# A change to a kernel

A Trainium2 kernel in Tile for eight cores. Each change is traced through the code before it is run; then its result is given, and at the end why.

## The inputs

From the reference program:

~~~python
kernel_name = 'mk_hybrid_d1_jaxref_r8_e7793c'
~~~

The reference program's inputs, by name, type and shape, before any split over the cores:

~~~text
L0_attn_a_x: bfloat16 [16, 512, 128]
L0_attn_a_Wqk: bfloat16 [128, 256]
L0_attn_a_bqk: bfloat16 [256]
L0_attn_a_Wv: bfloat16 [128, 128]
L0_attn_a_bv: bfloat16 [128]
L0_attn_a_Wn: bfloat16 [128, 16]
L0_attn_a_bn: bfloat16 [16]
L0_attn_a_Wo: bfloat16 [128, 128]
L0_attn_a_bo: bfloat16 [128]
L0_attn_b_wq: bfloat16 [128, 128]
L0_attn_b_bq: bfloat16 [128]
L0_attn_b_wk: bfloat16 [128, 128]
L0_attn_b_bk: bfloat16 [128]
L0_attn_b_wv: bfloat16 [128, 128]
L0_attn_b_bv: bfloat16 [128]
L0_attn_b_wo: bfloat16 [128, 128]
L0_attn_b_bo: bfloat16 [128]
L0_ffn_router_w: bfloat16 [128, 16]
L0_ffn_gate_w: bfloat16 [16, 128, 128]
L0_ffn_up_w: bfloat16 [16, 128, 128]
L0_ffn_down_w: bfloat16 [16, 128, 128]
~~~

## The kernel

This version passes the check below.

~~~python
import numpy as np
import concourse.bass as bass
import concourse.tile as tile
from concourse import mybir
from concourse.libnrt import (
    PhysicalAddress,
    get_dma_mask_from_physical,
    logical_to_physical_core_id,
)
from concourse.kernels.custom_comms.operand import DstId, remote_transfer
F32 = mybir.dt.float32
F16 = mybir.dt.float16
BF = mybir.dt.bfloat16
U32 = mybir.dt.uint32
A = mybir.AluOpType
AF = mybir.ActivationFunctionType
AX = mybir.AxisListType
GROUPS = [list(range(8))]
EPS = 1e-5
CAP = 1280.0
HOLD = (0, 6)
NB, NT, D, E, H = 2, 4, 128, 16, 16
SCALE = float(1.0 / np.sqrt(np.float32(8.0)))
def input_shard_spec():
    return {"L0_attn_a_x": (("core_a", "core_b", "hbm"), None, None)}
def _consts():
    p = np.arange(128)
    c16, c32 = {}, {}
    c16["tri"] = (p[:, None] < p[None, :]).astype(np.float32)
    c16["ones"] = np.ones((128, 128), np.float32)
    c16["amask"] = ((p % 64)[:, None] <= np.arange(64)[None, :]).astype(np.float32)
    c16["bd"] = (p[:, None] // 8 == p[None, :] // 8).astype(np.float32)
    r = np.arange(96)
    c16["bm"] = ((p // 8)[:, None] == (r // 6)[None, :]).astype(np.float32)
    c16["bms"] = c16["bm"] / 16
    c16["sx"] = np.full((128, 1), 1 / 16, np.float32)
    c16["id"] = np.eye(128, dtype=np.float32)
    c32["id"] = np.eye(128, dtype=np.float32)
    c32["pm"] = np.stack([((p // 8) % 4 == j) for j in range(4)], 1).astype(np.float32)
    c32["it"] = (p[:, None] + 128 * np.arange(4)[None, :]).astype(np.float32)
    c32["i16"] = np.tile(np.arange(16, dtype=np.float32)[None], (128, 1))
    return c16, c32
def _pack(d, dtype):
    off, cur, parts = {}, 0, []
    for k, v in d.items():
        off[k] = (cur, v.shape[1])
        cur += v.shape[1]
        parts.append(v)
    return np.concatenate(parts, 1).astype(dtype), off
def kernel(tc, ins, outs):
    nc = tc.nc
    I = {k[3:]: v for k, v in ins.items()}
    out = outs[0]
    V, S, G, T = nc.vector, nc.scalar, nc.gpsimd, nc.tensor
    n16, o16 = _pack(_consts()[0], np.float16)
    n32, o32 = _pack(_consts()[1], np.float32)
    d16 = nc.inline_tensor(n16, name="cst16")
    d32 = nc.inline_tensor(n32, name="cst32")
    lt = nc.inline_tensor((np.arange(8)[None, :] < np.arange(8)[:, None]).astype(np.float32), name="ltab")
    from contextlib import ExitStack, nullcontext
    with ExitStack() as es:
        cp = es.enter_context(tc.sbuf_pool(name="cp", bufs=1))
        wk = es.enter_context(tc.sbuf_pool(name="wk", bufs=2))
        ps = es.enter_context(tc.psum_pool(name="ps", bufs=1))
        dr = es.enter_context(tc.tile_pool(name="dr", bufs=1, space=bass.MemoryType.DRAM))
        def two(shape, dtype=F32, name="two"):
            return ps.tile(shape, dtype, name=name, tag="two", bufs=3)
        def one(shape, dtype=F32, name="one"):
            return ps.tile(shape, dtype, name=name, tag="one", bufs=2)
        X = [cp.tile([128, NT, D], F32, name=f"X{b}") for b in range(NB)]
        xb = [cp.tile([128, NT, D], BF, name=f"xb{b}") for b in range(NB)]
        for b in range(NB):
            nc.sync.dma_start(out=xb[b][:], in_=I["attn_a_x"][b].rearrange("(p c) d -> p c d", c=NT))
        c16 = cp.tile([128, n16.shape[1]], F16, name="c16")
        c32 = cp.tile([128, n32.shape[1]], F32, name="c32")
        nc.scalar.dma_start(out=c16[:], in_=d16[:, :])
        nc.scalar.dma_start(out=c32[:], in_=d32[:, :])
        def C16(k):
            o, n = o16[k]
            return c16[:, o:o + n]
        def C32(k):
            o, n = o32[k]
            return c32[:, o:o + n]
        def load(key, shape, src, eng):
            t = cp.tile(shape, BF, name="w_" + key)
            eng.dma_start(out=t[:], in_=src)
            return t
        Wqk = load("Wqk", [128, 256], I["attn_a_Wqk"][:, :], nc.scalar)
        Wn = load("Wn", [128, 16], I["attn_a_Wn"][:, :], nc.scalar)
        Wv = load("Wv", [128, 128], I["attn_a_Wv"][:, :], nc.scalar)
        rows = cp.tile([1, 784], BF, name="rows")
        ro, cur = {}, 0
        for k in ["attn_a_bqk", "attn_a_bn", "attn_b_bq", "attn_b_bk", "attn_b_bv", "attn_b_bo"]:
            ro[k] = (cur, I[k].shape[0])
            cur += I[k].shape[0]
        def row(k, lo=0, n=None):
            o, m = ro[k]
            return rows[:, o + lo:o + lo + (n or m)]
        def rowload(k):
            nc.sync.dma_start(out=row(k), in_=I[k][:].rearrange("(o n) -> o n", o=1))
        for k in ["attn_a_bqk", "attn_a_bn"]:
            rowload(k)
        bkv = cp.tile([128, 2, 128], BF, name="bkv")
        boa = cp.tile([128, 128], BF, name="boa")
        nc.sync.dma_start(out=bkv[:, 0, :], in_=I["attn_a_bqk"][128:256].partition_broadcast(128))
        nc.sync.dma_start(out=bkv[:, 1, :], in_=I["attn_a_bv"][:].partition_broadcast(128))
        nc.sync.dma_start(out=boa[:], in_=I["attn_a_bo"][:].partition_broadcast(128))
        Wo = load("Wo", [128, 128], I["attn_a_Wo"][:, :], nc.sync)
        wb4 = [load(k, [128, 128], I["attn_b_" + k][:, :], nc.sync) for k in ["wq", "wk", "wv", "wo"]]
        Rw = load("rw", [128, 16], I["ffn_router_w"][:, :], nc.sync)
        for k in ["attn_b_bq", "attn_b_bk", "attn_b_bv", "attn_b_bo"]:
            rowload(k)
        Wg = load("wg", [128, E, 128], I["ffn_gate_w"].rearrange("e d h -> d e h"), nc.sync)
        Wu = load("wu", [128, E, 128], I["ffn_up_w"].rearrange("e d h -> d e h"), nc.sync)
        Wd = load("wd", [128, E, 128], I["ffn_down_w"].rearrange("e d h -> d e h"), nc.sync)
        pid = nc.sync.partition_id()
        ltm = cp.tile([1, 8], F32, name="ltm")
        nc.sync.dma_start(out=ltm[:], in_=lt[bass.ds(pid, 1), :])
        onesb = cp.tile([1, 128], BF, name="onesb")
        V.memset(onesb[:], 1.0)
        zz = cp.tile([128, 512], F16, name="zz")
        V.memset(zz[:], 0.0)
        def warm(n):
            zp = one([128, 512], name="zp")
            for _ in range(n):
                T.matmul(zp[:], lhsT=zz[:, 0:128], rhs=zz[:], start=True, stop=True)
        warm(18)
        mh = cp.tile([128, 4], F32, name="mh")
        V.memset(mh[:], -0.5)
        idb = cp.tile([128, 128], BF, name="idb")
        V.tensor_copy(out=idb[:], in_=C16("id"))
        Wnr = cp.tile([128, 16, 8], BF, name="Wnr")
        V.tensor_copy(out=Wnr[:], in_=Wn[:].unsqueeze(2).to_broadcast([128, 16, 8]))
        bnr = cp.tile([1, 16, 8], BF, name="bnr")
        V.tensor_copy(out=bnr[:], in_=row("attn_a_bn").unsqueeze(2).to_broadcast([1, 16, 8]))
        bc = cp.tile([128, 8], F32, name="bc")
        def bias_cols(lo, cols):
            p = one([128, 8], name="bcp")
            for i, c in enumerate(cols):
                T.matmul(p[:, i:i + 1], lhsT=c, rhs=onesb[:, 0:1], start=True, stop=True)
            V.tensor_copy(out=bc[:, lo:lo + len(cols)], in_=p[:, 0:len(cols)])
        WbT = cp.tile([128, 4, 128], BF, name="WbT")
        Rwc = cp.tile([128, 16], F32, name="Rwc")
        ltk = cp.tile([1, 8, 128], F16, name="ltk")
        def early_setup():
            bias_cols(0, [row("attn_a_bqk", 0, 128), row("attn_a_bqk", 128, 128), bnr[:].rearrange("o a b -> o (a b)")])
            V.tensor_scalar(out=bc[:, 5:6], in0=bc[:, 2:3], scalar1=-1.0, scalar2=None, op0=A.mult)
        def late_setup():
            pm = one([128, 16], name="rwm")
            T.matmul(pm[:], lhsT=C16("ones"), rhs=Rw[:], start=True, stop=True)
            V.tensor_copy(out=Rwc[:], in_=Rw[:])
            V.scalar_tensor_tensor(out=Rwc[:], in0=pm[:], scalar=-1.0 / D, in1=Rwc[:], op0=A.mult, op1=A.add)
            bias_cols(3, [row("attn_b_bq"), row("attn_b_bk")])
            wtp = one([128, 4, 128], BF, name="wtp")
            for i in range(4):
                T.transpose(wtp[:, i, :], wb4[i][:], idb[:])
            S.copy(out=WbT[:], in_=wtp[:])
        vpad = []
        def pads():
            for b in range(NB):
                vpad.append([wk.tile([128, 2, NT, 128], F16, name=f"vpad{b}{q}", tag="h", bufs=18) for q in range(2)])
                for q in range(2):
                    G.memset(vpad[b][q][:].rearrange("p a b c -> p (a b c)"), 0.0)
        def bias(bank, r):
            T.matmul(bank, lhsT=onesb[:], rhs=r.unsqueeze(1).to_broadcast([1, NT, 128]), start=True, stop=False,
                     skip_group_check=True)
        def norm(b, nat=False, src=None):
            rs, nm = yield from norm1(b, src)
            return (yield from norm2(b, rs, nm, nat, src))
        pow_mark, xn_mark, x_mark = {}, {}, {}
        def norm1(b, src=None):
            st = wk.tile([128, NT, 6], F32, name="st")
            mv = wk.tile([128, NT, 2], F32, name="mv")
            for i in range(NT):
                V.bn_stats(out=st[:, i, :], in_=(src or X[b])[:, i, :])
            for i in range(NT):
                V.bn_aggr(out=mv[:, i, :], in_=st[:, i, :])
            yield
            rs = wk.tile([128, NT], F32, name="rs")
            V.tensor_scalar(out=rs[:], in0=mv[:, :, 1], scalar1=EPS, scalar2=None, op0=A.add)
            pow_mark[b] = G.tensor_tensor(out=rs[:], in0=rs[:], in1=mh[:], op=A.pow)
            nm = wk.tile([128, NT], F32, name="nmr")
            V.scalar_tensor_tensor(out=nm[:], in0=mv[:, :, 0], scalar=-1.0, in1=rs[:], op0=A.mult, op1=A.mult)
            return rs, nm
        def norm2(b, rs, nm, nat=False, src=None):
            xn = wk.tile([128, NT, D], F16, name="xn")
            for i in range(NT):
                if i < 2:
                    S.activation(out=xn[:, i, :], in_=(src or X[b])[:, i, :], func=AF.Identity, scale=rs[:, i:i + 1],
                                 bias=nm[:, i:i + 1])
                else:
                    xn_mark[b] = V.tensor_scalar(out=xn[:, i, :], in0=(src or X[b])[:, i, :], scalar1=rs[:, i:i + 1],
                                                 scalar2=nm[:, i:i + 1], op0=A.mult, op1=A.add)
            yield
            tp = one([128, NT, D], F16, name="tp")
            for i in range(NT):
                T.transpose(tp[:, i, :], xn[:, i, :], C16("id"))
            xT = wk.tile([128, NT * D], F16, name="xT", bufs=4)
            if nat:
                S.copy(out=xT[:].rearrange("d (p i) -> d i p", i=NT), in_=tp[:])
            else:
                S.copy(out=xT[:], in_=tp[:].rearrange("p a b -> p (a b)"))
            return xT
        def attn_a(b):
            xT = yield from norm(b, True, xb[b])
            warm(2)
            pa = two([128, 2, 512], name="pa")
            T.matmul(pa[:, 0, :], lhsT=Wnr[:].rearrange("p a b -> p (a b)"), rhs=xT[:], start=True, stop=True)
            T.matmul(pa[:, 1, :], lhsT=Wqk[:, 0:128], rhs=xT[:], start=True, stop=True)
            en = wk.tile([128, 512], F32, name="en", tag="f32a")
            S.activation(out=en[:], in_=pa[:, 0, :], func=AF.Exp, scale=-1.0, bias=bc[:, 5:6])
            qT = wk.tile([128, 512], F16, name="qTa")
            V.scalar_tensor_tensor(out=qT[:], in0=pa[:, 1, :], scalar=bc[:, 0:1], in1=en[:], op0=A.add, op1=A.mult)
            yield
            pk = one([128, 512], name="pk")
            T.matmul(pk[:], lhsT=Wqk[:, 128:256], rhs=xT[:], start=True, stop=True)
            warm(3)
            kT = wk.tile([128, 512], F16, name="kTa")
            S.activation(out=kT[:], in_=pk[:], func=AF.Identity, bias=bc[:, 1:2])
            qTm = wk.tile([128, 4, 512], F16, name="qTm", tag="qTm")
            for j in range(4):
                V.tensor_scalar(out=qTm[:, j, :], in0=qT[:], scalar1=C32("pm")[:, j:j + 1], scalar2=None, op0=A.mult)
            yield
            sm = {}
            def scores(gp, cpi):
                sp = two([128, 2, 2, 4, 64], name="sp")
                for c in range(2):
                    ch = cpi * 2 + c
                    for sub in range(2):
                        t0 = ch * 128 + sub * 64
                        for gg in range(2):
                            g = gp * 2 + gg
                            T.matmul(sp[sub * 64:sub * 64 + 64, gg, c, :, :],
                                     lhsT=kT[32 * g:32 * g + 32, t0:t0 + 64],
                                     rhs=qTm[32 * g:32 * g + 32, :, t0:t0 + 64], start=True, stop=True)
                m = sm[gp, cpi] = wk.tile([128, 2, 2, 4, 64], F16, name="sm", tag="h", bufs=18)
                mask = C16("amask").unsqueeze(1).to_broadcast([128, 16, 64])
                if gp == 0:
                    S.copy(out=m[:], in_=sp[:])
                    mv = m[:].rearrange("p a b j t -> p (a b j) t")
                    G.tensor_tensor(out=mv, in0=mv, in1=mask, op=A.mult)
                else:
                    V.tensor_tensor(out=m[:], in0=sp[:], in1=mask, op=A.mult)
            scores(0, 0)
            yield
            scores(0, 1)
            yield
            pkv = two([128, 2, NT, 128], name="pkv")
            for i in range(NT):
                xi = xT[:, i * 128:(i + 1) * 128]
                T.matmul(pkv[:, 0, i, :], lhsT=xi, rhs=Wqk[:, 128:256], start=True, stop=True)
                T.matmul(pkv[:, 1, i, :], lhsT=xi, rhs=Wv[:], start=True, stop=True)
            kv = wk.tile([128, 2, NT, 128], F16, name="kv", tag="kv")
            V.tensor_tensor(out=kv[:], in0=pkv[:], in1=bkv[:].unsqueeze(2).to_broadcast([128, 2, NT, 128]), op=A.add)
            vv = kv[:, 1].rearrange("p c (g j d) -> p c g j d", g=4, j=4)
            vp = vpad[b]
            for j in range(4):
                V.tensor_copy(out=vp[j // 2][:, j % 2].rearrange("p c (g j d) -> p c g j d", g=4, j=4)[:, :, :, j, :],
                              in_=vv[:, :, :, j, :])
            yield
            scores(1, 0)
            yield
            stt = wk.tile([128, 8, 128], F16, name="stt")
            V.memset(stt[:, 0, :], 0.0)
            stp = two([128, 8, 128], name="stp")
            for n in range(1, 8):
                full, half = n // 2, n % 2
                items = [(i, 0, 128) for i in range(full)] + ([(full, 0, 64)] if half else [])
                for q, (i, lo, hi) in enumerate(items):
                    T.matmul(stp[:, n, :], lhsT=kv[lo:hi, 0, i, :], rhs=kv[lo:hi, 1, i, :],
                             start=(q == 0), stop=(q == len(items) - 1))
            V.tensor_tensor(out=stt[:, 1:8, :], in0=stp[:, 1:8, :], in1=C16("bd").unsqueeze(1).to_broadcast([128, 7, 128]),
                            op=A.mult)
            G.tensor_tensor(out=X[b][:], in0=xb[b][:], in1=boa[:].unsqueeze(1).to_broadcast([128, NT, D]), op=A.add)
            yield
            scores(1, 1)
            yield
            cx = two([128, 2, 512], name="cx")
            for sub in range(2):
                for c in range(NT):
                    T.matmul(cx[:, sub, c * 64:c * 64 + 64], lhsT=stt[:, c * 2 + sub, :],
                             rhs=qT[:, c * 128 + sub * 64:c * 128 + sub * 64 + 64],
                             start=(c == 0), stop=False, skip_group_check=True)
            for c in range(NT):
                yield
                for g in range(4):
                    for j in range(4):
                        for sub in range(2):
                            T.matmul(cx[32 * g:32 * g + 32, sub, c * 64:c * 64 + 64],
                                     lhsT=vp[j // 2][sub * 64:sub * 64 + 64, j % 2, c, 32 * g:32 * g + 32],
                                     rhs=sm[g // 2, c // 2][sub * 64:sub * 64 + 64, g % 2, c % 2, j, :],
                                     start=False, stop=(j == 3), skip_group_check=True)
            yield
            cT = wk.tile([128, NT, 2, 64], F16, name="cT")
            S.copy(out=cT[:].rearrange("p c s t -> p s c t"),
                   in_=cx[:, :, 0:256].rearrange("p s (c t) -> p s c t", c=NT))
            py = one([128, NT, D], name="py")
            for i in range(NT):
                T.matmul(py[:, i, :], lhsT=cT[:].rearrange("d c s t -> d (c s t)").rearrange("d (p i) -> d i p", i=NT)[:, i, :], rhs=Wo[:], start=True, stop=True)
            x_mark[b] = V.tensor_tensor(out=X[b][:], in0=X[b][:], in1=py[:], op=A.add)
        def route(f, b, oh, osum):
            tp = one([128, NT, D], name="tpx")
            for i in range(NT):
                T.transpose(tp[:, i, :], X[b][:, i, :], C32("id"))
            xT32 = wk.tile([128, NT * D], F32, name="xT32", tag="f32a")
            S.copy(out=xT32[:], in_=tp[:].rearrange("p a b -> p (a b)"))
            yield
            f.rs[b], f.nm[b] = yield from norm1(b)
            pl = one([128, NT, E], name="pl")
            for i in range(NT):
                T.matmul(pl[:, i, :], lhsT=xT32[:, i * 128:(i + 1) * 128], rhs=Rwc[:], start=True, stop=True)
            yield
            l = wk.tile([128, NT, E], F32, name="l")
            V.tensor_copy(out=l[:], in_=pl[:])
            m8 = wk.tile([128, NT, 8], F32, name="m8")
            ix = wk.tile([128, NT, 8], U32, name="ix")
            for i in range(NT):
                V.max(out=m8[:, i, :], in_=l[:, i, :])
            for i in range(NT):
                V.max_index(out=ix[:, i, :], in_max=m8[:, i, :], in_values=l[:, i, :])
            yield
            f.sel[b] = l, m8
            xf = wk.tile([128, NT, 2], F32, name="xf")
            V.tensor_copy(out=xf[:], in_=ix[:, :, 0:2])
            V.tensor_tensor(out=oh[:], in0=xf[:].unsqueeze(3).to_broadcast([128, NT, 2, E]),
                            in1=C32("i16").unsqueeze(1).unsqueeze(1).to_broadcast([128, NT, 2, E]), op=A.is_equal)
            with nc.allow_low_precision(reason="counts of at most 4 are exact"):
                V.tensor_reduce(out=osum, in_=oh.rearrange("p i k e -> p (k e) i"), op=A.add, axis=AX.X)
        def weigh(f, b):
            l, m8 = f.sel[b]
            rs = f.rs[b]
            xT = yield from norm2(b, rs, f.nm[b])
            ls = wk.tile([128, NT, E + 2], F32, name="ls")
            top = m8[:, :, 0:1]
            V.tensor_tensor(out=ls[:, :, 0:E], in0=l[:], in1=top.to_broadcast([128, NT, E]), op=A.subtract)
            V.tensor_tensor(out=ls[:, :, E:E + 2], in0=m8[:, :, 0:2], in1=top.to_broadcast([128, NT, 2]), op=A.subtract)
            yield
            V.tensor_tensor(out=ls[:], in0=ls[:], in1=rs[:].unsqueeze(2).to_broadcast([128, NT, E + 2]), op=A.mult)
            th = wk.tile([128, NT, E + 2], F32, name="th")
            S.activation(out=th[:], in_=ls[:], func=AF.Tanh, scale=0.5)
            V.tensor_scalar(out=ls[:], in0=th[:], scalar1=-1.0, scalar2=1.0, op0=A.mult, op1=A.add)
            V.reciprocal(out=ls[:], in_=ls[:])
            V.scalar_tensor_tensor(out=ls[:], in0=th[:], scalar=1.0, in1=ls[:], op0=A.add, op1=A.mult)
            yield
            sm = wk.tile([128, NT], F32, name="smx")
            V.tensor_reduce(out=sm[:], in_=ls[:, :, 0:E], op=A.add, axis=AX.X)
            V.reciprocal(out=sm[:], in_=sm[:])
            pk = wk.tile([128, NT, 2], F32, name="pkk")
            V.tensor_tensor(out=pk[:], in0=ls[:, :, E:E + 2], in1=sm[:].unsqueeze(2).to_broadcast([128, NT, 2]), op=A.mult)
            return xT, pk
        class Round:
            pass
        def routing(f, b):
            yield from route(f, b, f.oh[:, b], f.osum[:, b, :])
        def weights(f, b):
            f.xT[b], pk = yield from weigh(f, b)
            V.tensor_tensor(out=f.ohp[:, b * NT:(b + 1) * NT], in0=f.oh[:, b],
                            in1=pk[:].unsqueeze(3).to_broadcast([128, NT, 2, E]), op=A.mult)
        def new_round(rnd):
            f = Round()
            f.rnd = rnd
            f.oh = cp.tile([128, NB, NT, 2, E], F16, name=f"oh{rnd}")
            f.osum = cp.tile([128, NB, 32], F16, name=f"osum{rnd}")
            f.ohp = cp.tile([128, NB * NT, 2, E], F32, name=f"ohp{rnd}")
            f.xT, f.sel, f.rs, f.nm, f.h = [None] * NB, {}, {}, {}, {}
            return f
        def exchange(f, todo):
            rnd, ohs, osum, ohp = f.rnd, f.oh, f.osum, f.ohp
            pc = one([128, 32], name="pc")
            for b in range(NB):
                T.matmul(pc[:], lhsT=C16("ones"), rhs=osum[:, b, :], start=(b == 0), stop=(b == 1))
            mine = cp.tile([128, 32], F16, name=f"mine{rnd}")
            every = cp.tile([128, 8, 32], F16, name=f"every{rnd}")
            V.tensor_copy(out=mine[:], in_=pc[:])
            with tc.collective(replica_groups=GROUPS, shared_outs=[every[:]], sems=1) as cc:
                (recv,) = cc.sems
                inc = cc.remote_dma_broadcast_einops(every[:], mine[:], remote_sem=recv, repeat="R p f -> S p R f")
                cc.wait_inc(recv, inc, acquire=[every[:]])
            together(*[weights(f, b) for b in todo])
            pr = one([128, NB, NT, 32], name="pr")
            prf = pr[:].rearrange("p b i e -> p (b i) e")
            for b in range(NB):
                oc = ohs[:, b].rearrange("p i k e -> p i (k e)")
                T.matmul(pr[:, b], lhsT=C16("tri"), rhs=osum[:, b:b + 1, :].to_broadcast([128, NT, 32]), start=(b == 0),
                         stop=False, skip_group_check=True)
                for j in range(NT - 1):
                    T.matmul(pr[:, b, j + 1:NT], lhsT=C16("id"), rhs=oc[:, j:j + 1, :].to_broadcast([128, NT - 1 - j, 32]),
                             start=False, stop=(b == 0 and j == 2), skip_group_check=True)
            T.matmul(pr[:, 1], lhsT=C16("ones"), rhs=osum[:, 0:1, :].to_broadcast([128, NT, 32]), start=False, stop=False,
                     skip_group_check=True)
            for r in range(8):
                T.matmul(prf, lhsT=ltk[:, r, :], rhs=every[0:1, r:r + 1, :].to_broadcast([1, NB * NT, 32]), start=False,
                         stop=(r == 7), skip_group_check=True)
            kp = wk.tile([128, 2, E, NB * NT], F16, name="kp", bufs=1)
            V.scalar_tensor_tensor(out=kp[:].rearrange("p k e i -> p i k e"),
                                   in0=prf.rearrange("p i (k e) -> p i k e", k=2), scalar=CAP, in1=ohp[:], op0=A.is_lt,
                                   op1=A.mult)
            pw = one([128, 128], name="pw")
            for k in range(2):
                f.mark_pe = T.matmul(pw[:], lhsT=kp[:, k].rearrange("p e i -> p (e i)"), rhs=C16("id"), start=(k == 0),
                                   stop=(k == 1))
            wT = wk.tile([128, 128], F16, name="wT", bufs=1)
            f.mark_v = V.tensor_copy(out=wT[:], in_=pw[:])
            wdr = dr.tile([E, NB, 512], F16, name=f"wdr{rnd}")
            nc.sync.dma_start(out=wdr[:].rearrange("e b (i t) -> (e b i) t", i=NT), in_=wT[:])
            f.wb = [cp.tile([128, E, 512], F16, name=f"wb{b}", tag=f"wb{b}") for b in range(NB)]
            for b in range(NB):
                for q in range(4):
                    nc.sync.dma_start(out=f.wb[b][:, q * 4:q * 4 + 4],
                                      in_=wdr[q * 4:q * 4 + 4, b, :].partition_broadcast(128))
        def hidden(f, b):
            for ep in range(E // 2):
                g = two([128, 2, 512], name="g")
                u = two([128, 2, 512], name="u")
                n = b * 8 + ep
                with tc.issue_after(f.mark_pe.ins) if n >= HOLD[f.rnd] + 2 else nullcontext():
                    for k in range(2):
                        T.matmul(g[:, k, :], lhsT=Wg[:, ep * 2 + k, :], rhs=f.xT[b][:], start=True, stop=True)
                    for k in range(2):
                        T.matmul(u[:, k, :], lhsT=Wu[:, ep * 2 + k, :], rhs=f.xT[b][:], start=True, stop=True)
                sg = wk.tile([128, 2, 512], F16, name="sg")
                S.activation(out=sg[:], in_=g[:], func=AF.Silu)
                h = f.h[b, ep] = wk.tile([128, 2, 512], F16, name="h", tag="h", bufs=18)
                with tc.issue_after(f.mark_v.ins) if n >= HOLD[f.rnd] else nullcontext():
                    V.tensor_tensor(out=h[:], in0=u[:], in1=sg[:], op=A.mult)
                yield
        def down(f, b):
            y = one([128, NT, D], name="y")
            for ep in range(E // 2):
                h = f.h[b, ep]
                eng = G if ep in (0, 3) else V
                eng.tensor_tensor(out=h[:], in0=h[:], in1=f.wb[b][:, ep * 2:ep * 2 + 2, :], op=A.mult)
                for k in range(2):
                    for i in range(NT):
                        T.matmul(y[:, i, :], lhsT=h[:, k, i * 128:(i + 1) * 128], rhs=Wd[:, ep * 2 + k, :],
                                 start=(ep == 0 and k == 0 and i == 0), stop=(ep == 7 and k == 1),
                                 skip_group_check=True)
                yield
            if f.rnd == 0:
                V.tensor_tensor(out=X[b][:], in0=X[b][:], in1=y[:], op=A.add)
            else:
                finish(b, y)
        als = [cp.tile([128, 8, NT * D], BF, name=f"al{b}") for b in range(NB)]
        def clear(b):
            G.memset(als[b][:].rearrange("p r f -> p (r f)"), 0.0)
        def to_root(logical, slot):
            phys = [logical_to_physical_core_id(logical - logical % 8 + r, slot, trn_type="TRN2") for r in range(8)]
            return phys[0], sum(get_dma_mask_from_physical(p, phys[0]).bit_count() for p in phys)
        def finish(b, y):
            yo = cp.tile([128, NT * D], BF, name=f"yo{b}")
            V.tensor_tensor(out=yo[:].rearrange("p (i d) -> p i d", i=NT), in0=X[b][:], in1=y[:], op=A.add)
            al, cc = als[b], f2.cc
            recv = cc.sems[b]
            for arm in tc.SwitchCoreId([mybir.EngineType.Pool]):
                rank = arm.logical % 8
                root, total = to_root(arm.logical, arm.node_id_4)
                pa = PhysicalAddress.from_phys(root)
                cc.remote_dma_fused([remote_transfer(
                    dst_ids=[DstId(rid=pa.rid, pnc=pa.pnc)],
                    dma_engine_mask=get_dma_mask_from_physical(arm.pa.phys, root),
                    remote_sem=recv.sem, src=yo[:], dst=al[:, rank, :])])
                if rank == 0:
                    cc.wait_inc(recv, total, acquire=[al[:]])
            ov = out.rearrange("(r b) (p c) d -> b p r (c d)", b=NB, c=NT)
            for q, eng in enumerate((nc.sync, nc.scalar)):
                eng.dma_start(out=ov[b][:, q * 4:q * 4 + 4], in_=al[:, q * 4:q * 4 + 4, :])
        def pre_b(f, b):
            xT = yield from norm(b)
            yield
            pq = two([128, 2, 512], name="pq")
            T.matmul(pq[:, 0, :], lhsT=WbT[:, 0, :], rhs=xT[:], start=True, stop=True)
            T.matmul(pq[:, 1, :], lhsT=WbT[:, 1, :], rhs=xT[:], start=True, stop=True)
            qT = wk.tile([128, 512], F16, name="qTb")
            kT = wk.tile([128, 512], F16, name="kTb")
            S.activation(out=qT[:], in_=pq[:, 0, :], func=AF.Identity, bias=bc[:, 3:4])
            S.activation(out=kT[:], in_=pq[:, 1, :], func=AF.Identity, bias=bc[:, 4:5])
            yield
            pv = two([128, 2, NT, 128], name="pv")
            bias(pv[:, 0], row("attn_b_bq"))
            bias(pv[:, 1], row("attn_b_bv"))
            for i in range(NT):
                xi = xT[:, i * 128:(i + 1) * 128]
                T.matmul(pv[:, 0, i, :], lhsT=xi, rhs=WbT[:, 0, :], start=False, stop=True, skip_group_check=True)
                T.matmul(pv[:, 1, i, :], lhsT=xi, rhs=WbT[:, 2, :], start=False, stop=True, skip_group_check=True)
            qv = wk.tile([128, 2, NT, 128], F16, name="qv", tag="kv")
            S.copy(out=qv[:], in_=pv[:])
            yield
            qm = wk.tile([128, 4, 512], F16, name="qm", tag="qTm")
            for j in range(4):
                (G if b == 1 or j == 3 else V).tensor_scalar(out=qm[:, j, :], in0=qT[:], scalar1=C32("pm")[:, j:j + 1], scalar2=None, op0=A.mult)
            kk = wk.tile([128, 512], F16, name="kk")
            V.tensor_tensor(out=kk[:, 0:256], in0=kT[:, 0:256], in1=kT[:, 256:512], op=A.add)
            V.tensor_tensor(out=kk[:, 256:512], in0=kT[:, 0:256], in1=kT[:, 256:512], op=A.subtract)
            f.qm, f.kk, f.qv, f.oT, f.kT = qm, kk, qv, None, kT
            f.M = wk.tile([128, NT, H], F32, name="M")
        def score_b(f, b):
            qm, kk, M = f.qm, f.kk, f.M
            for qt in range(NT):
                for gp in range(2):
                    for j in range(4):
                        sc = two([128, 2, 512], name="sc")
                        for gg in range(2):
                            g = gp * 2 + gg
                            T.matmul(sc[:, gg, :], lhsT=qm[32 * g:32 * g + 32, j, qt * 128:(qt + 1) * 128],
                                     rhs=kk[32 * g:32 * g + 32, :], start=True, stop=True)
                        ab = wk.tile([128, 2, 256], F16, name="ab", bufs=3)
                        S.activation(out=ab[:], in_=sc[:, :, 256:512], func=AF.Abs)
                        for gg in range(2):
                            h = 4 * (gp * 2 + gg) + j
                            junk = wk.tile([128, 256], F16, name="junk", bufs=6)
                            V.tensor_tensor_reduce(out=junk[:], in0=sc[:, gg, 0:256], in1=ab[:, gg, :], op0=A.add,
                                                   op1=A.max, scale=1.0, scalar=-3.0e38, accum_out=M[:, qt, h:h + 1])
                        yield
        def select_b(f, b):
            qv, kT, M = f.qv, f.kT, f.M
            pm = one([16, 512], name="pmt")
            for qt in range(NT):
                T.transpose(pm[:, qt * 128:(qt + 1) * 128], M[:, qt, :], C32("id"))
            yield
            t8 = wk.tile([16, 8], F32, name="t8")
            i8 = wk.tile([16, 8], U32, name="i8")
            V.max(out=t8[:], in_=pm[:])
            V.max_index(out=i8[:], in_max=t8[:], in_values=pm[:])
            f8 = wk.tile([16, 8], F32, name="f8")
            V.tensor_copy(out=f8[:], in_=i8[:])
            hid = C16("id")[0:16, 0:16].unsqueeze(2).to_broadcast([16, 16, 6])
            bi = wk.tile([16, 16, 6], F16, name="bi")
            bx = wk.tile([16, 16, 6], F16, name="bx")
            V.tensor_tensor(out=bi[:], in0=f8[:, 0:6].unsqueeze(1).to_broadcast([16, 16, 6]), in1=hid, op=A.mult)
            V.scalar_tensor_tensor(out=bx[:], in0=t8[:, 0:6].unsqueeze(1).to_broadcast([16, 16, 6]), scalar=-0.5, in1=hid,
                                   op0=A.mult, op1=A.mult)
            yield
            pi = one([128, 96], name="pi")
            T.matmul(pi[:], lhsT=C16("ones")[0:16, :], rhs=bi[:].rearrange("h a u -> h (a u)"), start=True, stop=True)
            o = wk.tile([128, NT, 96], F16, name="o")
            V.tensor_tensor(out=o[:], in0=pi[:].unsqueeze(1).to_broadcast([128, NT, 96]),
                            in1=C32("it").unsqueeze(2).to_broadcast([128, NT, 96]), op=A.is_equal)
            yield
            pqs = one([128, 96], name="pqs")
            for i in range(NT):
                T.matmul(pqs[:], lhsT=qv[:, 0, i, :], rhs=o[:, i, :], start=(i == 0), stop=(i == NT - 1))
            qb = wk.tile([128, 96], F16, name="qb")
            V.tensor_tensor(out=qb[:], in0=pqs[:], in1=C16("bm"), op=A.mult)
            yield
            pss = one([128, NT, 96], name="pss")
            T.matmul(pss[:], lhsT=C16("ones")[0:16, :],
                     rhs=bx[:].rearrange("h a u -> h (a u)").unsqueeze(1).to_broadcast([16, NT, 96]), start=True, stop=False,
                     skip_group_check=True)
            for i in range(NT):
                T.matmul(pss[:, i, :], lhsT=kT[:, i * 128:(i + 1) * 128], rhs=qb[:], start=False, stop=True,
                         skip_group_check=True)
            eT = wk.tile([128, NT, 96], F16, name="eT")
            S.activation(out=eT[:], in_=pss[:], func=AF.Exp, scale=SCALE)
            yield
            po = one([96, NT, 128], F16, name="po")
            for i in range(NT):
                T.transpose(po[:, i, :], o[:, i, :], C16("id"))
            oT = wk.tile([96, NT, 128], F16, name="oT")
            S.copy(out=oT[:], in_=po[:])
            yield
            pcx = one([128, 96], name="pcx")
            for i in range(NT):
                T.matmul(pcx[:], lhsT=qv[:, 1, i, :], rhs=eT[:, i, :], start=(i == 0), stop=(i == NT - 1))
            cb = wk.tile([128, 96], F16, name="cb")
            V.tensor_tensor(out=cb[:], in0=pcx[:], in1=C16("bms"), op=A.mult)
            yield
            pcw = one([96, 132], name="pcw")
            for i in range(NT):
                T.matmul(pcw[:, 128:129], lhsT=eT[:, i, :], rhs=C16("sx"), start=(i == 0), stop=(i == NT - 1))
            sme = wk.tile([96, 1], F32, name="sme")
            V.reciprocal(out=sme[:], in_=pcw[:, 128:129])
            T.matmul(pcw[:, 0:128], lhsT=cb[:], rhs=WbT[:, 3, :], start=True, stop=True, skip_group_check=True)
            cw = wk.tile([96, 128], F16, name="cw")
            V.tensor_scalar(out=cw[:], in0=pcw[:, 0:128], scalar1=sme[:], scalar2=None, op0=A.mult)
            yield
            py = one([128, NT, D], name="pyb")
            bias(py[:], row("attn_b_bo"))
            for i in range(NT):
                T.matmul(py[:, i, :], lhsT=oT[:, i, :], rhs=cw[:], start=False, stop=True, skip_group_check=True)
            V.tensor_tensor(out=X[b][:], in0=X[b][:], in1=py[:], op=A.add)
        def together(*gens):
            live = [g if isinstance(g, tuple) else (g, 1) for g in gens]
            while live:
                for g in list(live):
                    for _ in range(g[1]):
                        if next(g[0], live) is live:
                            live.remove(g)
                            break
        def take(gen, n):
            for _ in range(n):
                next(gen, None)
        f1, f2 = new_round(0), new_round(1)
        a0, a1 = attn_a(0), attn_a(1)
        take(a0, 2)
        take(a1, 2)
        with tc.issue_after(xn_mark[1].ins):
            early_setup()
        pads()
        for _ in range(6):
            next(a0), next(a1)
        with tc.issue_after(xn_mark[1].ins):
            late_setup()
        together(a0, a1)
        with tc.issue_after(x_mark[1].ins):
            V.tensor_copy(out=ltk[:], in_=ltm[:].unsqueeze(2).to_broadcast([1, 8, 128]))
        together(routing(f1, 0), routing(f1, 1))
        exchange(f1, [0, 1])
        together(hidden(f1, 0))
        together(down(f1, 0))
        together(hidden(f1, 1))
        b0, b1 = Round(), Round()
        together(pre_b(b0, 0), (down(f1, 1), 2))
        s0, p1 = score_b(b0, 0), pre_b(b1, 1)
        take(p1, 3)
        take(s0, 14)
        take(p1, 1)
        take(s0, 4)
        take(p1, 1)
        take(s0, 4)
        take(p1, 1)
        together(s0)
        s1 = score_b(b1, 1)
        def steps(gen, ratio):
            for _ in gen:
                take(s1, ratio)
        steps(select_b(b0, 0), 1)
        steps(routing(f2, 0), 1)
        steps(weights(f2, 0), 1)
        with tc.issue_after(pow_mark[0].ins):
            clear(0)
            clear(1)
        together(s1)
        together(select_b(b1, 1))
        together(routing(f2, 1))
        exchange(f2, [1])
        with tc.collective(replica_groups=GROUPS, shared_outs=[al[:] for al in als], sems=2) as f2.cc:
            together(hidden(f2, 0))
            together(down(f2, 0))
            together(hidden(f2, 1))
            together(down(f2, 1))
~~~

## The check

Each version is built for the chip and then run in the instruction-level simulator with its race detector on. The run must end, and the outputs must be finite and agree with the reference within bounds. A version can fail by a data race, a semaphore race, a deadlock, NaN or inf, wrong values, a read of memory that it has not written, or a refusal by the build. The simulator fills memory that was never written with NaN and refuses most reads of bytes that still belong to an earlier tile. Tile gives a tile its slot at its first write; tiles of one tag take their slots in the order in which the code first writes them, while other ready work may be reordered; a deadlock over slots is found when the kernel is built. The race detector takes semaphore waits and drains, with what follows from them, as order. Queue order serves between TensorE's matmuls and transposes, except in the row-tile case below; on another engine it does not order a compute instruction's write after an earlier compute instruction's read, whatever the distance. It also counts as data races, when nothing orders them, two engines on one PSUM bank and 32-partition quadrant, reads included; two matmuls from different row tiles of one tiling mode into one bank and quadrant; and two Pool instructions in which different Q7 cores both read or both write the same 16 partitions, the cores being counted from each operand's start partition. A wait on an engine's compute instruction covers its earlier compute instructions. Most reads of SBUF or PSUM bytes last written under another tensor's name are refused, padding included.

## Change 1, to the kernel above

~~~diff
--- before.py
+++ after.py
@@ -124,7 +124,7 @@
             zp = one([128, 512], name="zp")
             for _ in range(n):
                 T.matmul(zp[:], lhsT=zz[:, 0:128], rhs=zz[:], start=True, stop=True)
-        warm(18)
+        warm(16)
         mh = cp.tile([128, 4], F32, name="mh")
         V.memset(mh[:], -0.5)
         idb = cp.tile([128, 128], BF, name="idb")
@@ -179,10 +179,11 @@
             rs = wk.tile([128, NT], F32, name="rs")
             V.tensor_scalar(out=rs[:], in0=mv[:, :, 1], scalar1=EPS, scalar2=None, op0=A.add)
             pow_mark[b] = G.tensor_tensor(out=rs[:], in0=rs[:], in1=mh[:], op=A.pow)
+            return rs, mv
+        def norm2(b, rs, mv, nat=False, src=None):
             nm = wk.tile([128, NT], F32, name="nmr")
-            V.scalar_tensor_tensor(out=nm[:], in0=mv[:, :, 0], scalar=-1.0, in1=rs[:], op0=A.mult, op1=A.mult)
-            return rs, nm
-        def norm2(b, rs, nm, nat=False, src=None):
+            with tc.issue_after(xn_mark[0].ins) if nat and b == 1 else nullcontext():
+                V.scalar_tensor_tensor(out=nm[:], in0=mv[:, :, 0], scalar=-1.0, in1=rs[:], op0=A.mult, op1=A.mult)
             xn = wk.tile([128, NT, D], F16, name="xn")
             for i in range(NT):
                 if i < 2:
@@ -273,27 +274,35 @@
                             op=A.mult)
             G.tensor_tensor(out=X[b][:], in0=xb[b][:], in1=boa[:].unsqueeze(1).to_broadcast([128, NT, D]), op=A.add)
             yield
-            scores(1, 1)
-            yield
-            cx = two([128, 2, 512], name="cx")
+            cx = one([128, 2, NT, 64], name="cx")
+            def ctx(gs, cs):
+                for c in cs:
+                    for g in gs:
+                        for j in range(4):
+                            for sub in range(2):
+                                T.matmul(cx[32 * g:32 * g + 32, sub, c, :],
+                                         lhsT=vp[j // 2][sub * 64:sub * 64 + 64, j % 2, c, 32 * g:32 * g + 32],
+                                         rhs=sm[g // 2, c // 2][sub * 64:sub * 64 + 64, g % 2, c % 2, j, :],
+                                         start=False, stop=(j == 3), skip_group_check=True)
             for sub in range(2):
                 for c in range(NT):
-                    T.matmul(cx[:, sub, c * 64:c * 64 + 64], lhsT=stt[:, c * 2 + sub, :],
+                    T.matmul(cx[:, sub, c, :], lhsT=stt[:, c * 2 + sub, :],
                              rhs=qT[:, c * 128 + sub * 64:c * 128 + sub * 64 + 64],
-                             start=(c == 0), stop=False, skip_group_check=True)
-            for c in range(NT):
-                yield
-                for g in range(4):
-                    for j in range(4):
-                        for sub in range(2):
-                            T.matmul(cx[32 * g:32 * g + 32, sub, c * 64:c * 64 + 64],
-                                     lhsT=vp[j // 2][sub * 64:sub * 64 + 64, j % 2, c, 32 * g:32 * g + 32],
-                                     rhs=sm[g // 2, c // 2][sub * 64:sub * 64 + 64, g % 2, c % 2, j, :],
-                                     start=False, stop=(j == 3), skip_group_check=True)
+                             start=(c == 0 and sub == 0), stop=False, skip_group_check=True)
+            yield
+            scores(1, 1)
+            yield
+            ctx((0, 1), (0, 1))
+            yield
+            ctx((0, 1), (2, 3))
+            yield
+            ctx((2, 3), (0, 1))
+            yield
+            ctx((2, 3), (2, 3))
             yield
             cT = wk.tile([128, NT, 2, 64], F16, name="cT")
             S.copy(out=cT[:].rearrange("p c s t -> p s c t"),
-                   in_=cx[:, :, 0:256].rearrange("p s (c t) -> p s c t", c=NT))
+                   in_=cx[:])
             py = one([128, NT, D], name="py")
             for i in range(NT):
                 T.matmul(py[:, i, :], lhsT=cT[:].rearrange("d c s t -> d (c s t)").rearrange("d (p i) -> d i p", i=NT)[:, i, :], rhs=Wo[:], start=True, stop=True)
~~~

### Trace

1. The hunks, in order.
   - `warm(18)` becomes `warm(16)`: fewer matmuls into one "one" tile `zp`.
   - `norm1` now returns `rs, mv`. `norm2` computes `nm`, under `tc.issue_after(xn_mark[0].ins)` when `nat and b == 1`. This touches SBUF tags `mv` and `nmr` (2 buffers each).
   - `attn_a`: `cx` moves from tag "two" `[128, 2, 512]` to tag "one" `[128, 2, NT, 64]`. It is first written before `scores(1, 1)`. A helper `ctx(gs, cs)` replaces the loop over `c`, and the start flag becomes `c == 0 and sub == 0`.
   - `S.copy` into `cT` reads `cx[:]` whole.

2. `warm(16)`. Each trip writes all of `zp` with `start=True, stop=True`, and nothing reads it. Sixteen trips leave the same state as eighteen, so only time changes.

3. The `norm1`/`norm2` split. Does `xn_mark[0]` exist when it is used? `take(a0, 2)` runs a0 through the yield after `bn_aggr` and then the yield after the `xn` loop. Trips i = 2, 3 of that loop set `xn_mark[0]`. Only after that does `take(a1, 2)` reach `norm2` with b = 1. For other calls the conditional expression picks `nullcontext()` before the dictionary is looked up. The edge is from one Vector instruction to an earlier Vector instruction, and a0's `xn` does not depend on a1, so no cycle appears.

4. Who holds `mv` longer? `f.nm[b]` now holds `mv` until `weights`. In round 0, `routing(f1, 0)` and `routing(f1, 1)` write two `mv` tiles, which fills both buffers. `weights` for both reads them inside `exchange(f1, [0, 1])`, before the next `norm1` in `pre_b`. In round 1, `weights(f2, 0)` reads its `mv` before `routing(f2, 1)` writes another. `scalar_tensor_tensor` on Vector still reads `mv[:, :, 0]` with `rs` from Pool, a cross-engine dependency that Tile tracks. The values are the same, and slots suffice.

5. Slots of tag "one" (2 buffers, one bank each). Does `cx` in that tag deadlock? `[2, 4, 64]` fp32 is 512 × 4 = 2048 bytes, exactly one bank. Before `together(a0, a1)` each generator has made 2 + 6 = 8 advances, so it stands after `scores(1, 0)`. `late_setup` has by then written `rwm`, `bcp` and `wtp`, and all three have readers that precede `cx` in the code. Inside `together`, advance 9 writes `stp`, and advance 10 writes `cx` of a0, then of a1, filling both slots. The next "one" tile is `py` of a0, after the copy to `cT` has read a0's `cx`. That frees a slot, and `py` of a1 follows a1's copy likewise. The "two" tag loses two users. No slot cycle appears.

6. Accumulation bits. `start=(c == 0 and sub == 0)` is true once, for a matmul with K = 128 and M = 128. The Trainium skill's PSUM page says such a first matmul clears the bits over the whole 2 KiB bank in the quadrants written, here all four. The other seven state matmuls write disjoint 64-column blocks, find clear bits and overwrite. With two start flags sub 1 would have cleared sub 0's bits, but the condition prevents that. The `ctx` matmuls then add where bits are set. The sums are those of the old version.

7. Reads in `ctx`. `ctx((0, 1), ...)` reads `sm[0, 0]` and `sm[0, 1]`, written by `scores(0, *)`. `ctx((2, 3), ...)` reads `sm[1, 0]` and `sm[1, 1]`, the latter from `scores(1, 1)` before them. `vp` is filled at advance 7. All sixteen pairs (g, c) are covered: 2×2 four times. The copy gives `cx[:]` of shape (128, 2, 4, 64) against `p s c t`, the same shape, and every column was written.

8. Row tiles in `ctx`. The lines are `T.matmul(cx[32 * g:32 * g + 32, sub, c, :], lhsT=vp[...][sub * 64:sub * 64 + 64, ...], rhs=sm[...][sub * 64:sub * 64 + 64, ...])`. K = 64 and M = 32. sub = 0 takes array rows 0-63, and sub = 1 takes rows 64-127: two row tiles of one tiling mode. Where do the outputs land?
   - First trip, g = 0, c = 0, j = 0: sub 0 writes partitions 0-31, bytes 0-255 of the bank. sub 1 writes partitions 0-31, bytes 4·256 = 1024 to 1279.
   - Middle, g = 1, c = 2, j = 1: partitions 32-63, bytes 512-767 and 1536-1791.
   - Last, g = 3, c = 3, j = 3: partitions 96-127, bytes 768-1023 and 1792-2047.

   Both members of every pair are in one 2048-byte bank and one quadrant. In the old tile, `sub` stepped 512 fp32, a whole bank, so the two row tiles had separate banks.

9. Does anything order the pair? They are adjacent TensorE instructions with no reader between them. Tile's dependency tracking gives two TensorE instructions only queue order, which does not cover different row tiles. The Trainium skill's PSUM page states that different row tiles may not access the same bank at the same time, that software must synchronize them, and that two such writes of one tiling mode into one bank and quadrant raise a collision. The check counts it as a data race. No wait or drain lies between sub 0 and sub 1 in the inner loop.

10. Contrast within the code. `scores` puts `gg`, hence row tile 32g, in its own bank: one `gg` holds 2·4·64 = 512 fp32. `sc[:, gg, :]` in `score_b` does the same. The state matmuls into `cx` use all 128 rows and are not row-tiled against each other. Only the new `ctx` packs two row tiles into one bank.

11. Weighing. The edits to `warm`, the norm and the bits close, and so do the slots and read orders. The adjacent sub 0 / sub 1 matmuls share bank and quadrant from the first `ctx` trip on every schedule, with numerically right intent. The forecast is a data race in the form of a PSUM bank conflict, met at the first `ctx((0, 1), (0, 1))`.

Verdict before the run: it fails with a data race (chance of passing: 4 in 100).

### Result

The version failed with a data race.

~~~text
concourse.bass_interp.WorkerRaceCondition: Worker process crashed during simulation: 1 (exit code 1), 2 (exit code 1), 3 (exit code 1), 4 (exit code 1), 5 (exit code 1), 6 (exit code 1), 7 (exit code 1), 8 (exit code 1)
Worker 1 raised bass_rust.PsumBankConflict: PSUM bank conflict (core 0): PE WRITE(cx_466) and the earlier PE WRITE(cx_466) both use PSUM bank 1, partitions 0-31, and nothing orders them: the earlier instruction is PE instruction #344 and engine PE is only synchronized with PE instructions through #264. PSUM collision: two Tensor Engine matmuls from different row tiles (stationary operands at SBUF partitions 0 and 64, tiling mode 64x32) write the same PSUM bank quadrant (partitions 0-31 and 0-31) without ordering. The PE array runs different row tiles of one tiling mode concurrently; on trn2 th [cut]
Prior Instruction I-506 :  PE Matmult wait:S[Pool_88]>=9 out=[dt.float32@cx_466_set:[[512, 32], [1, 64]]] in=[dt.float16@sm_319_set:[[1024, 64], [1, 64]], dt.float16@vpad00_242_set:[[1024, 64], [1, 32]]] start_tensor_calc=False stop_tensor_calc=False tile_size=(64, 32) tile_position=(0, 0) ldweights=False  layer=timed_kernel
Current Instruction I-507 :  PE Matmult out=[dt.float32@cx_466_set+256:[[512, 32], [1, 64]]] in=[dt.float16@sm_319_set+65536:[[1024, 64], [1, 64]], dt.float16@vpad00_242_set+65536:[[1024, 64], [1, 32]]] start_tensor_calc=False stop_tensor_calc=False tile_size=(64, 32) tile_position=(64, 0) ldweights=False  layer=timed_kernel
Prior Instruction Traceback:
File "kernel.py", line 612, in kernel
together(a0, a1)
File "kernel.py", line 595, in together
if next(g[0], live) is live:
File "kernel.py", line 295, in attn_a
ctx((0, 1), (0, 1))
File "kernel.py", line 283, in ctx
T.matmul(c
~~~

## Trying a fix

Steps 8 and 9 found this: I-506 writes cx_466 from SBUF partition 0, I-507 writes cx_466+256 from partition 64, both in bank 1, partitions 0-31. The repair tried here gives each sub its own bank; two "one" tiles per generator would exceed that tag's two slots.

~~~diff
--- before.py
+++ after.py
@@ -275,5 +275,5 @@
             G.tensor_tensor(out=X[b][:], in0=xb[b][:], in1=boa[:].unsqueeze(1).to_broadcast([128, NT, D]), op=A.add)
             yield
-            cx = one([128, 2, NT, 64], name="cx")
+            cx = two([128, 2, 8, 64], name="cx")
             def ctx(gs, cs):
                 for c in cs:
@@ -289,5 +289,5 @@
                     T.matmul(cx[:, sub, c, :], lhsT=stt[:, c * 2 + sub, :],
                              rhs=qT[:, c * 128 + sub * 64:c * 128 + sub * 64 + 64],
-                             start=(c == 0 and sub == 0), stop=False, skip_group_check=True)
+                             start=(c == 0), stop=False, skip_group_check=True)
             yield
             scores(1, 1)
@@ -303,5 +303,5 @@
             cT = wk.tile([128, NT, 2, 64], F16, name="cT")
             S.copy(out=cT[:].rearrange("p c s t -> p s c t"),
-                   in_=cx[:])
+                   in_=cx[:, :, 0:NT, :])
             py = one([128, NT, D], name="py")
             for i in range(NT):
~~~

With 8 × 64 fp32 per sub, the row tiles at 0 and 64 write separate banks, each opened by its own start; the copy reads only written blocks. The risk is tag "two": both cx tiles now live across scores(1, 1), leaving one of three slots. Each sp there is released by its own Vector product, which needs no later tile, so the slots should suffice. Tag "one" loses a user. The early state matmuls and the ctx order stay. Chance of passing: 90 in 100.

The patched version passed the check.

The pass confirms that separate banks for the two `sub` row tiles remove the conflict, and that three "two" slots suffice with both `cx` tiles alive across `scores(1, 1)`; the patched version was not run on a chip. It cures the fault without a wait between the two matmuls of a pair. It gives up the one-bank `cx` and its place in tag "one". A bank for each `sub` is one repair and not the only possible one: a wait between two such matmuls would order them too. No hunk was tested alone.

## Why change 1 failed

Two row tiles of one tiling mode may not write one PSUM bank and quadrant unless something orders them; the Trainium skill's PSUM page gives the rule, and queue order does not meet it. In the passing kernel the shape `[128, 2, 512]` protected the pair, since `sub` stepped 512 fp32, one bank each.

A chip would be harmed: the skill page reports error 1004 for such writes at four or more fp32 columns per matmul, and these have 64.

The trace in hindsight. Steps 8 and 9 decided it, and both hold; the result confirms that Tile adds no wait between the two matmuls. The patched version keeps `ctx`, the state matmuls ahead of `scores(1, 1)`, the shorter `warm` and the norm split and passes, which settles those for the simulator. The single start flag of step 6 belonged to the one-bank tile: with a bank per `sub`, each bank has its own. The slot count of tag "one" with `cx` in it, in step 5, is settled by the failing version: a deadlock over slots is found when the kernel is built, and that version was built and ran up to `ctx`. The patched version takes `cx` from tag "two".

To carry over. When a PSUM tile is repacked into fewer banks, list the matmuls whose operands start at different row partitions and check that no two of them from different row tiles of one tiling mode, with nothing to order them, now write one bank and quadrant, whether or not they are neighbours; disjoint columns and queue order do not separate them.
